# A change to a kernel

A Trainium2 kernel in raw Bass. Each change is traced through the code before it is run; then its result is given, and at the end why.

## The inputs

From the reference program:

~~~python
kernel_name = 'mk_seq_preln_d1_jaxref_r4_a655c6'
~~~

The reference program's inputs, by name, type and shape:

~~~text
L0_attn_x: float32 [4, 512, 512]
L0_attn_Wq: float32 [512, 512]
L0_attn_bq: float32 [512]
L0_attn_Wk: float32 [512, 512]
L0_attn_bk: float32 [512]
L0_attn_Wv: float32 [512, 512]
L0_attn_bv: float32 [512]
L0_attn_Wbeta: float32 [512, 4]
L0_attn_bbeta: float32 [4]
L0_attn_Walpha: float32 [512, 4]
L0_attn_balpha: float32 [4]
L0_ffn_gate_W_packed: int32 [4096, 256]
L0_ffn_gate_scales: float32 [4096, 16]
L0_ffn_up_W_packed: int32 [4096, 256]
L0_ffn_up_scales: float32 [4096, 16]
L0_ffn_down_W_packed: int32 [512, 2048]
L0_ffn_down_scales: float32 [512, 128]
~~~

## The kernel

This version passes the check below. Parts that the changes do not touch are left out, as marked.

~~~python
from contextlib import ExitStack
import concourse.bass as bass
from concourse import mybir
F32 = mybir.dt.float32
F16 = mybir.dt.float16
I32 = mybir.dt.int32
ALU = mybir.AluOpType
ACT = mybir.ActivationFunctionType
NT = 16
NG = 8
NI = NG * 16
XS = 2.0 ** 11
QS = 2.0 ** 10
WS = 2.0 ** 10
IS = 2.0 ** -2
LS = 2.0 ** 8
CODE = WS * 2.0 ** 14
GK = 0.7978845608028654
CUB = 0.044715
class Lane:
    def __init__(self, marks, sem):
        self.marks, self.sem, self.items, self.count = marks, sem, [], 0
    def do(self, fn, mark=None):
        if mark is not None:
            self.count += 1
            assert mark not in self.marks, mark
            self.marks[mark] = (self.sem, self.count)
        self.items.append((fn, mark))
    def load(self, fn, mark, sem, value):
        self.marks[mark] = (sem, value)
        self.items.append((fn, (sem,)))
    def need(self, *names):
        self.items.append((None, names))
    def emit(self, eng):
        seen = {}
        for fn, x in self.items:
            if fn is None:
                for name in x:
                    sem, value = self.marks[name]
                    if seen.get(sem.name, 0) < value:
                        eng.wait_ge(sem, value)
                        seen[sem.name] = value
                continue
            ins = fn(eng)
            if isinstance(x, tuple) and len(x) == 1 and not isinstance(x[0], str):
                ins.then_inc(x[0], 16)
            elif x is not None:
                ins.then_inc(self.sem, 1)
def block_kernel(nc, x, wqkv, bqk, bv, wab, bab, codes, scales, out):
    with ExitStack() as ctx:
        def sb(name, shape, dt):
            return ctx.enter_context(nc.sbuf_tensor(name, shape, dt))
        def sem(name):
            return ctx.enter_context(nc.semaphore(name))
        X1 = sb("X1", [128, NT, 512], F32)
        XT = sb("XT", [128, 2, 4, NT * 128], F16)
        WR0 = sb("WR0", [128, 2, 12, 512], F16)
        WR1 = sb("WR1", [128, 2, 12, 512], F16)
        REG = sb("REG", [128, 2, 2, 2048], F32)
        vv = sb("vv", [128, 4, 512], F32)
        raw = sb("raw", [128, 2, 512], I32)
        scl = sb("scl", [128, 2, 512], F32)
        tb = sb("tb", [128, 512], I32)
        wf = sb("wf", [128, 2, 512], F32)
        xh = sb("xh", [128, 2, 512], F32)
        dec = sb("dec", [128, 2, 512], F32)
        att = sb("att", [128, 512], F32)
        kwb = sb("kwb", [128, 512], F32)
        lau = sb("lau", [128, 2, 2, 512], F16)
        lau_t = sb("lau_t", [128, 64], F32)
        la_h = sb("la_h", [128, 2, 64], F16)
        lower_h = sb("lower_h", [128, 128], F16)
        st = sb("st", [128, 2, 512], F32)
        fw = sb("fw", [128, 2, 512], F32)
        ihl_s = sb("ihl_s", [128, 4, 2, 512], F16)
        junk = sb("junk", [128, 512], mybir.dt.bfloat16)
        ident = sb("ident", [128, 128], F32)
        upper = sb("upper", [128, 128], F32)
        lower = sb("lower", [128, 128], F32)
        ones = sb("ones", [128, 128], F32)
        bvb = sb("bvb", [128, 512], F32)
        babb = sb("babb", [128, 8], F32)
        bqk_s = sb("bqk_s", [128, 8], F32)
        wab_f = sb("wab_f", [128, 4, 8], F32)
        wab_h = sb("wab_h", [128, 2, 4, 8], F16)
        z = sb("z", [128, NT, 8], F32)
        sm = sb("sm", [128, 9, 64], F32)
        bst = sb("bst", [128, 2, 6], F32)
        mv = sb("mv", [128, 2, 2], F32)
        rs = sb("rs", [128, 2, 2], F32)
        half = sb("half", [128, 4], F32)
        kn_s = sb("kn_s", [128, 2, 5, 4], F32)
        WR = [WR0, WR1]
        wq = WR1[:, :, :, :].rearrange("p a m n -> p (a m n)").rearrange("p (a k n) -> p a k n", a=2, k=4)
        qT = REG[:, 0, :, :].rearrange("p b (h t) -> p b h t", h=4)
        kT = REG[:, 1, :, :].rearrange("p b (h t) -> p b h t", h=4)
        flat = REG[:, :, :, :].rearrange("p a b n -> p (a b n)")
        stage = WR0[:, :, :, :].rearrange("p a m n -> p (a m n)").bitcast(F32)
        wsrc = [stage[:, 2048 * j:2048 * j + 2048].rearrange("p (k n) -> p k n", k=4) for j in range(3)]
        ihl_r = flat[:, 0:2048].bitcast(F16).rearrange("p (s a t) -> p s a t", s=4, a=2)
        PS = [ctx.enter_context(nc.psum_tensor(f"ps{i}", [128, 512], F32)) for i in range(8)]
        s_pe, s_act, s_dve, s_pool = sem("s_pe"), sem("s_act"), sem("s_dve"), sem("s_pool")
        s_x = [sem(f"s_x{b}") for b in range(7)]
        s_w = [sem(f"s_w{j}") for j in range(3)]
        s_c = sem("s_c")
        s_d = [sem(f"s_d{k}") for k in range(2)]
        s_o = sem("s_o")
        marks = {}
        PE, AC, DV, PL = (Lane(marks, s) for s in (s_pe, s_act, s_dve, s_pool))
        SP = Lane(marks, None)
        def h4(ap):
            return ap.rearrange("p (h t) -> p h t", h=4)
        xv = x.rearrange("(b i p) d -> b p i d", b=4, p=128)
        wv = wqkv.rearrange("(k p) n -> k p n", p=128)
        def load_x(b):
            SP.load(lambda e: e.dma_start(X1[:, 4 * b:4 * b + 4, :], xv[b]), ("x", b), s_x[b], 16)
        def load_w(j):
            SP.load(lambda e: e.dma_start(wsrc[j], wv[:, :, 512 * j:512 * j + 512].rearrange("k p n -> p k n")),
                    ("w", j), s_w[j], 16)
        for T in range(4):
            SP.load(lambda e, T=T: e.dma_start(X1[:, T, :], xv[0, :, T, :]), ("xt", T), s_x[(0, 4, 5, 6)[T]], 16)
        load_w(1)
        for f in (lambda e: e.dma_start(wab_f[:, :, :], wab.rearrange("(k p) n -> p k n", p=128)),
                  lambda e: e.dma_start(bqk_s[:, :], bqk),
                  lambda e: e.dma_start(bvb[:, :], bv.broadcast_to([128, 512])),
                  lambda e: e.dma_start(babb[:, :], bab.broadcast_to([128, 8]))):
            SP.load(f, ("consts",), s_c, 64)
# ... lines 128 to 132 left out
        def load_chunk(k):
            s = k % 2
            if k >= 2:
                SP.need(("wf", k - 2, 1))
            SP.load(lambda e: e.dma_start(raw[:, s, :], codes[k // 6, k % 6]), ("raw", k), s_d[s], 32 * (k // 2 + 1))
            src = scales[k // 6, k % 6]
            rep = bass.AP(src.tensor, src.offset, [[512, 8], [0, 16], [1, 512]])
            SP.load(lambda e: e.dma_start(scl[:, s, :], rep), ("scl", k), s_d[s], 32 * (k // 2 + 1))
        PL.do(lambda e: e.memset(ident[:, :], 0.0), "z0")
        PL.do(lambda e: e.memset(ones[:, :], 1.0), "ones")
        PL.do(lambda e: e.memset(half[:, :], -0.5), "half")
        PL.need("half")
        PL.do(lambda e: e.affine_select(out=ident[:, :], in_=ident[:, :], compare_op=ALU.not_equal, fill=1.0,
                                        base=0, pattern=[[-1, 128]], channel_multiplier=1), "ident")
        PL.do(lambda e: e.affine_select(out=upper[:, :], in_=ones[:, :], compare_op=ALU.is_ge, fill=0.0,
                                        base=0, pattern=[[1, 128]], channel_multiplier=-1), "upper")
        PL.do(lambda e: e.affine_select(out=lower[:, :], in_=ones[:, :], compare_op=ALU.is_gt, fill=0.0,
                                        base=0, pattern=[[-1, 128]], channel_multiplier=1), "lower")
        PL.need("lower")
        PL.do(lambda e: e.tensor_scalar(lower_h[:, :], lower[:, :], 1.0, None, ALU.mult), "lower_h")
        ring = [0, 1, 5, 6, 7]
        freed = {bank: [] for bank in range(8)}
        turn_of = [0]
        def take(*released_by):
            bank = ring[turn_of[0] % len(ring)]
            turn_of[0] += 1
            PE.need(*freed[bank])
            freed[bank] = released_by
            return PS[bank]
        def norm_stats(tag, T, xt, pre):
            s = T % 2
            DV.need(*pre)
            DV.do(lambda e: e.bn_stats(bst[:, s, :], xt), (tag, "bs", T))
            DV.need((tag, "bs", T))
            DV.do(lambda e: e.bn_aggr(mv[:, s, :], bst[:, s, :]), (tag, "mv", T))
        def norm_scale(tag, T):
            s = T % 2
            PL.need((tag, "mv", T))
            PL.do(lambda e: e.tensor_scalar(rs[:, s, 0:1], mv[:, s, 1:2], 1e-5, XS ** -2, ALU.add, ALU.mult),
                  (tag, "ve", T))
            PL.need((tag, "ve", T))
            PL.do(lambda e: e.tensor_tensor(rs[:, s, 1:2], rs[:, s, 0:1], half[:, 0:1], ALU.pow), (tag, "rs", T))
        def norm_apply(tag, T, xt, war):
            s = T % 2
            DV.need((tag, "rs", T), *war)
            DV.do(lambda e: e.tensor_scalar(xh[:, s, :], xt, mv[:, s, 0:1], rs[:, s, 1:2], ALU.subtract, ALU.mult),
                  (tag, "xh", T))
        def turn(tag, T, strided):
# ... lines 181 to 196 left out
            def low():
                DV.need((tag, "hi", T))
                DV.do(lambda e: e.tensor_tensor(lo, h4(bank[:, :]), hi, ALU.subtract), (tag, "lo", T))
            return low
        XP = [(0, 0), (1, 0), (0, 1)]
        def logits(T):
            PE.need(("n1", "hi", T), ("n1", "lo", T), "wab")
            n = 0
            for kt in range(4):
                for xp, wp in XP:
                    PE.do(lambda e, kt=kt, xp=xp, wp=wp, n=n: e.matmul(
                        PS[4][:, 8 * T:8 * T + 8], XT[:, xp, kt, 128 * T:128 * T + 128], wab_h[:, wp, kt, :],
                        start=(n == 0), stop=(n == 11)), ("lg", T) if n == 11 else None)
                    n += 1
        def prep_ab():
            DV.need(("consts",))
            AC.need(("consts",))
            AC.do(lambda e: e.mul(wab_h[:, 0, :, :], wab_f[:, :, :], QS), "wab_hi")
            DV.need("wab_hi")
            DV.do(lambda e: e.scalar_tensor_tensor(wab_h[:, 1, :, :], wab_f[:, :, :], QS, wab_h[:, 0, :, :],
                                                   ALU.mult, ALU.subtract), "wab")
        def wprep(j):
            AC.need(("w", j))
            for k in range(4):
                src, hi = wsrc[j][:, k, :], wq[:, 0, k, 512 * j:512 * j + 512]
                AC.do(lambda e, hi=hi, src=src: e.mul(hi, src, QS), ("wqh", k, j))
            def low(ks=range(4)):
                DV.need(("w", j))
                for k in ks:
                    src, hi = wsrc[j][:, k, :], wq[:, 0, k, 512 * j:512 * j + 512]
                    lo = wq[:, 1, k, 512 * j:512 * j + 512]
                    DV.need(("wqh", k, j))
                    DV.do(lambda e, hi=hi, lo=lo, src=src: e.scalar_tensor_tensor(lo, src, QS, hi, ALU.mult,
                                                                                 ALU.subtract), ("wql", k, j))
            return low
        def dq_bits(k):
            s = k % 2
            DV.need(("raw", k), ("scl", k))
            DV.do(lambda e: e.scalar_tensor_tensor(raw[:, s, :], raw[:, s, :], 12, raw[:, s, :],
                                                   ALU.logical_shift_left, ALU.bitwise_or), ("dt", k))
            DV.need(("dt", k))
            DV.do(lambda e: e.tensor_scalar(tb[:, :], raw[:, s, :], 9, 0x0E000E00, ALU.logical_shift_left,
                                            ALU.bitwise_and), ("du", k))
            DV.do(lambda e: e.tensor_scalar(raw[:, s, :], raw[:, s, :], 12, -0x7FFF8000, ALU.logical_shift_left,
                                            ALU.bitwise_and), ("dv", k))
            DV.need(("dv", k))
            DV.do(lambda e: e.tensor_tensor(tb[:, :], tb[:, :], raw[:, s, :], ALU.bitwise_or), ("dw", k))
        u16 = tb[:, :].bitcast(F16)
        def dq_mul(k):
            s, g, c = k % 2, k // 6, k % 6
            DV.need(("dw", k))
            for nib in range(2):
                if k >= 1:
                    DV.need(("wlo", k - 1, nib))
                DV.do(lambda e, nib=nib: e.scalar_tensor_tensor(wf[:, nib, :], u16[:, nib::2], CODE, scl[:, s, :],
                                                                ALU.mult, ALU.mult), ("wf", k, nib))
                buf, m = WR[g % 2], 2 * c + nib
                AC.need(("wf", k, nib))
                if g == 0:
                    AC.need(*[("wql", kt, j) for kt in range(4) for j in range(3)])
                if g == 1:
                    AC.need(("v", "mm", 3, 3))
                if g >= 2:
                    AC.need(("dn", 4 * (g - 1) - 1, 3))
                AC.do(lambda e, nib=nib, buf=buf, m=m: e.copy(buf[:, 0, m, :], wf[:, nib, :]), ("whi", k, nib))
                PL.need(("whi", k, nib))
                PL.do(lambda e, nib=nib, buf=buf, m=m: e.tensor_tensor(buf[:, 1, m, :], wf[:, nib, :], buf[:, 0, m, :],
                                                                      ALU.subtract), ("wlo", k, nib))
        def qkv(b, kind, h):
            for T in range(4 * b, 4 * b + 4):
                PE.need(("n1", "hi", T), ("n1", "lo", T))
            j = "qkv".index(kind)
            bank = take((kind, b, h))
            n = 0
            for kt in range(4):
                PE.need(("wqh", kt, j), ("wql", kt, j))
                for xp, wp in XP:
                    xs = XT[:, xp, kt, 512 * b:512 * b + 512]
                    if kind == "v":
                        lhs, rhs = xs[:, 128 * h:128 * h + 128], wq[:, wp, kt, 1024:1536]
                    else:
                        o = (0 if kind == "q" else 512) + 128 * h
                        lhs, rhs = wq[:, wp, kt, o:o + 128], xs
                    PE.do(lambda e, lhs=lhs, rhs=rhs, n=n: e.matmul(bank[:, :], lhs, rhs, start=(n == 0), stop=(n == 11)),
                          (kind, "mm", b, h) if n == 11 else None)
                    n += 1
            f = 1.0 / (XS * QS)
            def post():
                (AC if kind == "q" else DV).need(("consts",))
                if kind == "v":
                    DV.need((kind, "mm", b, h))
                    if b >= 1:
                        DV.need(("yl", 4 * b + h - 4))
                    DV.do(lambda e: e.scalar_tensor_tensor(vv[:, h, :], bank[:, :], f, bvb[:, :], ALU.mult, ALU.add),
                          (kind, b, h))
                elif kind == "q":
                    AC.need((kind, "mm", b, h))
                    AC.do(lambda e: e.activation(qT[:, b % 2, h, :], bank[:, :], ACT.Identity, bias=bqk_s[:, h:h + 1],
                                                 scale=f), (kind, b, h))
                else:
                    DV.need((kind, "mm", b, h))
                    DV.do(lambda e: e.tensor_scalar(kT[:, b % 2, h, :], bank[:, :], f, bqk_s[:, 4 + h:5 + h],
                                                    ALU.mult, ALU.add), (kind, b, h))
            return post
        KQ = [(k, h) for h in range(4) for k in "kq"]
        def gates():
            zl = PS[4][:, 0:128].rearrange("p (t g) -> p t g", g=8)
            DV.need(("lg", NT - 1))
            DV.do(lambda e: e.scalar_tensor_tensor(
                z[:, :, :], zl, 1.0 / (XS * QS), babb[:, :].unsqueeze(1).broadcast_to([128, NT, 8]),
                ALU.mult, ALU.add), "z")
            za, zb = z[:, :, 0:4], z[:, :, 4:8]
            def S(i):
                return sm[:, i, :].rearrange("p (t h) -> p t h", h=4)
            DV.need("z")
            DV.do(lambda e: e.tensor_scalar(S(0), za, -1.0, 80.0, ALU.mult, ALU.min), "g0")
            DV.do(lambda e: e.scalar_tensor_tensor(S(1), zb, -1.0, zb, ALU.mult, ALU.min), "g1")
            AC.need("g1")
            AC.do(lambda e: e.activation(sm[:, 0, :], sm[:, 0, :], ACT.Exp), "g2")
            AC.do(lambda e: e.activation(sm[:, 1, :], sm[:, 1, :], ACT.Exp), "g3")
            DV.need("g3")
            DV.do(lambda e: e.tensor_scalar(sm[:, 0, :], sm[:, 0, :], 1.0, None, ALU.add), "g4")
            DV.do(lambda e: e.tensor_scalar(sm[:, 2, :], sm[:, 1, :], 1.0, None, ALU.add), "g5")
            DV.need("g5")
            DV.do(lambda e: e.reciprocal(sm[:, 0, :], sm[:, 0, :]), "g6")
            DV.do(lambda e: e.tensor_scalar(sm[:, 3, :], sm[:, 2, :], -1.0, None, ALU.add), "g7")
            DV.need("g7")
            DV.do(lambda e: e.tensor_scalar(sm[:, 0, :], sm[:, 0, :], 1e-6, None, ALU.add), "g8")
            DV.do(lambda e: e.tensor_scalar(sm[:, 4, :], sm[:, 3, :], 0.0, None, ALU.is_equal), "g9")
            DV.do(lambda e: e.tensor_scalar(sm[:, 3, :], sm[:, 3, :], 1e-9, None, ALU.max), "g10")
# ... lines 327 to 345 left out
        def gates_sum():
            PE.need("la", "z", "upper", "lower", "ones")
            for i, m in enumerate((upper, ones, lower)):
                PE.do(lambda e, i=i, m=m: e.matmul(PS[4][:, 64 * i:64 * i + 64], m[:, :], sm[:, 0, :],
                                                  start=True, stop=True), "cum" if i == 2 else None)
            AC.need("cum")
            AC.do(lambda e: e.activation(sm[:, 6:9, :], PS[4][:, 0:192].rearrange("p (a n) -> p a n", a=3), ACT.Exp),
                  "cd")
            DV.need("cd", "beta")
            DV.do(lambda e: e.tensor_tensor(sm[:, 8, :], sm[:, 8, :], sm[:, 5, :], ALU.mult), "w2b")
        LA, BETA, CD, TD, W2B = 0, 5, 6, 7, 8
        def small4(i, T):
            return sm[:, i, 4 * T:4 * T + 4]
        def decay(T):
            s = T % 2
            bank = take(("dec", T))
            PE.need("lower_h", ("lau", T))
            PE.do(lambda e: e.matmul(bank[:, :], lower_h[:, :], lau[:, s, 0, :], start=True, stop=False))
            PE.do(lambda e: e.matmul(bank[:, :], lower_h[:, :], lau[:, s, 1, :], start=False, stop=True), ("D", T))
            AC.need(("D", T))
            if T >= 2:
                AC.need(("attn", T - 2))
            AC.do(lambda e: e.activation(dec[:, s, :], bank[:, :], ACT.Exp, scale=1.0 / LS), ("dec", T))
        def decay_rows(T):
            PL.need("lal", "upper")
            if T >= 2:
                PL.need(("D", T - 2))
            for p in range(2):
                PL.do(lambda e, p=p: e.tensor_tensor(
                    h4(lau[:, T % 2, p, :]), upper[:, :].unsqueeze(1).broadcast_to([128, 4, 128]),
                    la_h[:, p, 4 * T:4 * T + 4].unsqueeze(2).broadcast_to([128, 4, 128]), ALU.mult),
                    ("lau", T) if p else None)
        def decay_mask(T):
            s = T % 2
            PL.need(("dec", T))
            PL.do(lambda e: e.affine_select(out=h4(dec[:, s, :]), in_=h4(dec[:, s, :]), compare_op=ALU.is_ge, fill=0.0,
                                            base=0, pattern=[[0, 4], [1, 128]], channel_multiplier=-1), ("mask", T))
# ... lines 383 to 423 left out
        def weigh_k(T, kn):
            c, s = T % 4, T % 2
            if c < 3:
                DV.need(("kn", T), ("w2", T), ("ss", T))
                if T >= 1:
                    DV.need(("dl", T - 1 if c else T - 2))
                DV.do(lambda e: e.tensor_tensor(h4(kwb[:, :]), h4(kn[:, :]),
                                                kn_s[:, s, 4, :].unsqueeze(2).broadcast_to([128, 4, 128]), ALU.mult),
                      ("kw", T))
        def weigh_s(T):
            s = T % 2
            DV.need(("S", T), ("decw", T))
            if T >= 1:
                DV.need(("yl", T - 1))
            DV.do(lambda e: e.tensor_tensor(att[:, :], PS[4][:, :], dec[:, s, :], ALU.mult), ("attn", T))
        def mid(T):
# ... lines 440 to 454 left out
            if c >= 1:
                yg = take(("x1", T))
                PE.need(("state", T - 1))
                for h in range(4):
                    PE.do(lambda e, h=h: e.matmul(yg[:, 128 * h:128 * h + 128],
                                                  qT[:, b % 2, h, 128 * c:128 * c + 128],
                                                  st[:, (T - 1) % 2, 128 * h:128 * h + 128], start=True, stop=True),
                          ("yg", T) if h == 3 else None)
            if c < 3:
                DV.need(("dl", T))
                if c == 0:
                    if T >= 4:
                        DV.need(("yg", T - 1))
                    DV.do(lambda e: e.tensor_copy(st[:, s, :], dl[:, :]), ("state", T))
                else:
                    DV.need(("state", T - 1))
                    if T >= 2 and c == 2:
                        DV.need(("yg", T - 1))
                    for h in range(4):
                        hs = slice(128 * h, 128 * h + 128)
                        DV.do(lambda e, h=h, hs=hs: e.scalar_tensor_tensor(
                            st[:, s, hs], st[:, 1 - s, hs], sm[:, TD, 4 * T + h:4 * T + h + 1], dl[:, hs],
                            ALU.mult, ALU.add), ("state", T) if h == 3 else None)
            DV.need(("yl", T))
            DV.do(lambda e: e.tensor_tensor(X1[:, T, :], X1[:, T, :], yl[:, :], ALU.add), ("yla", T))
            DV.need(("yla", T))
            if c >= 1:
                DV.need(("yg", T))
                for h in range(4):
                    hs = slice(128 * h, 128 * h + 128)
                    DV.do(lambda e, h=h, hs=hs: e.scalar_tensor_tensor(
                        X1[:, T, hs], yg[:, hs], sm[:, CD, 4 * T + h:4 * T + h + 1], X1[:, T, hs],
                        ALU.mult, ALU.add), ("x1", T) if h == 3 else None)
            else:
                marks[("x1", T)] = marks[("yla", T)]
            norm_stats("n2", T, X1[:, T, :], [("x1", T)])
        def tail_norm(T):
            war = [("n2", "t", T - 2)] if T >= 2 else [("n1", "t", NT - 2 + T)]
            norm_apply("n2", T, X1[:, T, :], war)
        def tail_turn(T):
            return turn("n2", T, True)
        def pair(i):
            return (PS[2], PS[3]) if i < 12 or i % 2 else (PS[4], PS[5])
        def upgate(i):
            g, b, j = i // 16, (i % 16) // 4, i % 4
            buf = WR[g % 2]
            pg, pu = pair(i)
            if i == 12:
                PE.need(("attn", NT - 1), *freed[5])
            elif i == 13:
                PE.need(("inter", 11))
            elif i >= 12:
                PE.need(("inter", i - 2))
            elif i >= 1:
                PE.need(("inter", i - 1))
            for T in range(4 * b, 4 * b + 4):
                PE.need(("n2", "hi", T), ("n2", "lo", T))
            for o, bank, name in ((0, pg, "gate"), (4, pu, "up")):
                for c in range(2):
                    for nib in range(2):
                        PE.need(("whi", 6 * g + o // 2 + c, nib), ("wlo", 6 * g + o // 2 + c, nib))
                n = 0
                for kt in range(4):
                    for xp, wp in XP:
                        PE.do(lambda e, bank=bank, o=o, kt=kt, xp=xp, wp=wp, n=n: e.matmul(
                            bank[:, :], buf[:, wp, o + kt, 128 * j:128 * j + 128], XT[:, xp, kt, 512 * b:512 * b + 512],
                            start=(n == 0), stop=(n == 11)), (name, i) if n == 11 else None)
                        n += 1
        GS = 1.0 / (XS * WS)
        def slot(i):
            n, j = i // 4, i % 4
            return ihl_r[:, j] if n >= 3 and n % 2 else ihl_s[:, j]
        def act_tile(i):
            s, n = i % 2, i // 4
            pg, pu = pair(i)
            w = fw[:, s, :]
            ih = slot(i)
            AC.need(("gate", i))
            if i >= 2:
                AC.need(("ilo", i - 2))
            AC.do(lambda e: e.activation(w, pg[:, :], ACT.Square, scale=CUB ** 0.5 * GS), ("sq", i))
            DV.need(("sq", i))
            DV.do(lambda e: e.scalar_tensor_tensor(w, w, 1.0, pg[:, :], ALU.add, ALU.mult), ("pp", i))
            AC.need(("pp", i))
            AC.do(lambda e: e.activation(w, w, ACT.Tanh, scale=GK * GS), ("tanh", i))
            DV.need(("tanh", i))
            DV.do(lambda e: e.scalar_tensor_tensor(w, w, 1.0, pg[:, :], ALU.add, ALU.mult), ("wg", i))
            DV.need(("wg", i), ("up", i))
            DV.do(lambda e: e.scalar_tensor_tensor(w, w, 0.5 * GS * GS * IS, pu[:, :], ALU.mult, ALU.mult),
                  ("inter", i))
            AC.need(("inter", i))
            before = n - 1 if n < 3 else (2 if n == 4 else (n - 2 if n > 4 else -1))
            if before >= 0:
                AC.need(("dn", before, 3))
            AC.do(lambda e: e.copy(ih[:, 0, :], w), ("ihi", i))
            lane = PL if 8 <= i < 15 and i != 11 else DV
            lane.need(("ihi", i))
            lane.do(lambda e: e.tensor_tensor(ih[:, 1, :], w, ih[:, 0, :], ALU.subtract), ("ilo", i))
        def down(n, tt):
            g, b = n // 4, n % 4
            T = 4 * b + tt
            buf = WR[g % 2]
            bank = take(("ev", n, tt))
            m = 0
            for j in range(4):
                k = 6 * g + 4 + j // 2
                ih = slot(4 * n + j)
                PE.need(("whi", k, j % 2), ("wlo", k, j % 2), ("ilo", 4 * n + j))
                for ip, wp in ((0, 0), (0, 1), (1, 0)):
                    PE.do(lambda e, j=j, ih=ih, ip=ip, wp=wp, m=m: e.matmul(
                        bank[:, :], ih[:, ip, 128 * tt:128 * tt + 128], buf[:, wp, 8 + j, :],
                        start=(m == 0), stop=(m == 11)), ("dn", n, tt) if m == 11 else None)
                    m += 1
            def gather():
                DV.need(("dn", n, tt))
                DV.do(lambda e: e.scalar_tensor_tensor(
                    X1[:, T, :], bank[:, :], 1.0 / (WS * IS), X1[:, T, :], ALU.mult, ALU.add), ("ev", n, tt))
            return gather
        nk = 0
        started = [0]
        def dequant_start(limit):
            if nk == started[0] and nk < min(limit, 48):
                dq_bits(nk)
                started[0] += 1
        def dequant_finish():
            nonlocal nk
            if nk < started[0]:
                dq_mul(nk)
                if nk + 2 < 48:
                    load_chunk(nk + 2)
                nk += 1
        def dequant(limit):
            dequant_start(limit)
            dequant_finish()
        for k in range(2):
            load_chunk(k)
        lows = {}
        items = [(0, k, h) for k in "kq" for h in range(4)] + [(0, "v", h) for h in range(3)] + [(1,) + KQ[0]]
        nxt = [(1,) + it for it in KQ[1:]]
        def stats1(T):
            norm_stats("n1", T, X1[:, T, :], [("xt", T) if T < 4 else ("x", T // 4)])
            norm_scale("n1", T)
        for T in range(4):
            stats1(T)
            if T >= 1:
                norm_apply("n1", T - 1, X1[:, T - 1, :], [("n1", "t", T - 3)] if T >= 3 else [])
                lows[T - 1] = turn("n1", T - 1, False)
            if T >= 2:
                lows[T - 2]()
# ... lines 604 to 611 left out
        stats1(4)
        for T in range(4, NT):
            if T + 1 < NT:
                stats1(T + 1)
            norm_apply("n1", T, X1[:, T, :], [("n1", "t", T - 2)])
# ... lines 617 to 630 left out
        posts = [qkv(*nxt.pop(0))]
        for T in range(NT - 4, NT):
            logits(T)
        posts.append(qkv(*nxt.pop(0)))
# ... lines 635 to 645 left out
        for f in posts:
            f()
        dequant_start(6)
        for T in range(NT):
            b, c = T // 4, T % 4
            i = T - 4
            fill = []
            if b == 0:
                for _ in range(-(-len(nxt) // (4 - c))):
                    fill.append(nxt.pop(0))
            elif b < 3:
                fill += [(b + 1,) + KQ[2 * c], (b + 1,) + KQ[2 * c + 1]]
            if T + 3 < NT:
                fill.append(((T + 3) // 4, "v", (T + 3) % 4))
            kn = head(T, (lambda: norm_scale("n2", T - 1)) if T >= 1 else (lambda: None))
            if T + 1 < NT:
                decay(T + 1)
                decay_mask(T + 1)
            if T + 2 < NT:
                decay_rows(T + 2)
            first = [qkv(*f) for f in fill[:2]]
            if not fill:
                upgate(i)
            low = tail_turn(T - 1) if T >= 1 else None
            if T >= 1:
# ... lines 671 to 677 left out
            rest = [qkv(*f) for f in fill[2:]]
            if i > 0 and i % 4 == 0:
                rest += [down(i // 4 - 1, tt) for tt in range(4)]
            for f in rest:
                f()
            if i >= 0:
                if fill:
                    upgate(i)
                act_tile(i)
            if T < 13:
                dequant_finish()
            mid(T)
            if T in (0, 1, 2, 4, 6):
                dequant_start(6)
        norm_scale("n2", NT - 1)
        dequant_start(12)
        dequant_finish()
        g0 = [down(2, tt) for tt in range(3)]
        tail_norm(NT - 1)
        low = tail_turn(NT - 1)
        g0.append(down(2, 3))
        dequant_start(12)
        low()
        for f in g0[:3]:
            f()
        dequant_finish()
        g0[3]()
        ring[:] = [0, 1, 6, 7]
        for i in range(12, NI + 4):
            n, j = i // 4, i % 4
            if i < NI:
                upgate(i)
            f = down(n - 1, j) if n >= 4 else None
            if i == 12:
                dequant_start(12)
            if i < NI:
                act_tile(i)
                if i < 20:
                    if i in (12, 13):
                        dequant_finish()
                    if i in (12, 15, 17):
                        dequant_start(12)
                    if i in (16, 18):
                        dequant_finish()
                elif i % 16 >= 5 and i % 2:
                    dequant(6 * (i // 16 + 2))
            if f:
                f()
        ov = out.rearrange("(t p) d -> t p d", p=128)
        for T in range(NT):
            SP.need(("ev", NI // 4 - 4 + T // 4, T % 4))
            SP.load(lambda e, T=T: e.dma_start(ov[T], X1[:, T, :]), ("out",), s_o, 16 * NT)
        SP.need(("out",))
        block = ctx.enter_context(nc.Block())
        @block.sync
        def _(eng):
            SP.emit(eng)
        @block.gpsimd
        def _(eng):
            PL.emit(eng)
        @block.scalar
        def _(eng):
            AC.emit(eng)
        @block.vector
        def _(eng):
            DV.emit(eng)
        @block.tensor
        def _(eng):
            PE.emit(eng)
def kernel(**inputs):
# ... lines 748 to 752 left out
    def gu_codes(w):
        return w[n].T.reshape(2, 128, 8, 512).transpose(2, 0, 1, 3)
    def gu_scales(w):
        return w[n].T.reshape(2, 8, 8, 512).transpose(2, 0, 1, 3)
    codes = np.concatenate([gu_codes(a["ffn_gate_W_packed"]), gu_codes(a["ffn_up_W_packed"]),
                            a["ffn_down_W_packed"].T.reshape(8, 2, 128, 512)], axis=1)
# ... lines 759 to 772 left out
    args = [nc.dram_tensor(k, v.shape, mybir.dt.from_np(v.dtype), kind="ExternalInput").ap() for k, v in arrays.items()]
    out = nc.dram_tensor("y", (2048, 512), F32, kind="ExternalOutput").ap()
    block_kernel(nc, *args, out)
    r = run(nc, [arrays], core_ids=[0])
    return r.results[0]["y"].reshape(4, 512, 512)
~~~

## The check

Each version is built for the chip and then run in the instruction-level simulator with its race detector on. The run must end, and the outputs must be finite and agree with the reference within bounds. A version can fail by a data race, a semaphore race, a deadlock, NaN or inf, wrong values, a read of memory that it has not written, or a refusal by the build. The simulator fills memory that was never written with NaN and refuses most reads of bytes that still belong to an earlier tile.

## Change 1, to the kernel above

~~~diff
--- before.py
+++ after.py
@@ -9,7 +9,7 @@
 NT = 16
 NG = 8
 NI = NG * 16
-XS = 2.0 ** 11
+XS = 2.0 ** 9
 QS = 2.0 ** 10
 WS = 2.0 ** 10
 IS = 2.0 ** -2
@@ -62,23 +62,12 @@
         scl = sb("scl", [128, 2, 512], F32)
         tb = sb("tb", [128, 512], I32)
         wf = sb("wf", [128, 2, 512], F32)
-        xh = sb("xh", [128, 2, 512], F32)
-        dec = sb("dec", [128, 2, 512], F32)
-        att = sb("att", [128, 512], F32)
-        kwb = sb("kwb", [128, 512], F32)
-        lau = sb("lau", [128, 2, 2, 512], F16)
         lau_t = sb("lau_t", [128, 64], F32)
         la_h = sb("la_h", [128, 2, 64], F16)
         lower_h = sb("lower_h", [128, 128], F16)
-        st = sb("st", [128, 2, 512], F32)
         fw = sb("fw", [128, 2, 512], F32)
         ihl_s = sb("ihl_s", [128, 4, 2, 512], F16)
         junk = sb("junk", [128, 512], mybir.dt.bfloat16)
-        ident = sb("ident", [128, 128], F32)
-        upper = sb("upper", [128, 128], F32)
-        lower = sb("lower", [128, 128], F32)
-        ones = sb("ones", [128, 128], F32)
-        bvb = sb("bvb", [128, 512], F32)
         babb = sb("babb", [128, 8], F32)
         bqk_s = sb("bqk_s", [128, 8], F32)
         wab_f = sb("wab_f", [128, 4, 8], F32)
@@ -90,11 +79,27 @@
         rs = sb("rs", [128, 2, 2], F32)
         half = sb("half", [128, 4], F32)
         kn_s = sb("kn_s", [128, 2, 5, 4], F32)
+        bigA = sb("bigA", [128, 3072], F32)
+        bigB = sb("bigB", [128, 2048], F32)
+        bigC = sb("bigC", [128, 1024], F32)
+        def two(ap):
+            return ap.rearrange("p (s n) -> p s n", s=2)
+        st, xh = two(bigA[:, 0:1024]), two(bigA[:, 1024:2048])
+        lau = bigA[:, 2048:3072].bitcast(F16).rearrange("p (s a n) -> p s a n", s=2, a=2)
+        dec, att, kwb = two(bigB[:, 0:1024]), bigB[:, 1024:1536], bigB[:, 1536:2048]
+        ident, upper, lower, ones = (bigC[:, 128 * j:128 * j + 128] for j in range(4))
+        bvb = bigC[:, 512:1024]
+        WRX = bigA[:, :].bitcast(F16).rearrange("p (g a s k n) -> p g a s k n", g=2, a=2, s=3, k=2)
+        R = [two(bigB[:, 512 * j:512 * j + 512]) for j in range(4)]
+        s5b, tS, ub = bigB[:, 0:256], bigB[:, 512:1024], two(bigB[:, 1024:2048])
+        wf2 = two(bigC[:, :])
+        TB = [REG[:, b % 2, b // 2, :].bitcast(F16).rearrange("p (a t k n) -> p a t k n", a=2, t=4, k=2)
+              for b in range(4)]
         WR = [WR0, WR1]
         wq = WR1[:, :, :, :].rearrange("p a m n -> p (a m n)").rearrange("p (a k n) -> p a k n", a=2, k=4)
         qT = REG[:, 0, :, :].rearrange("p b (h t) -> p b h t", h=4)
         kT = REG[:, 1, :, :].rearrange("p b (h t) -> p b h t", h=4)
-        flat = REG[:, :, :, :].rearrange("p a b n -> p (a b n)")
+        flat = vv[:, :, :].rearrange("p a n -> p (a n)")
         stage = WR0[:, :, :, :].rearrange("p a m n -> p (a m n)").bitcast(F32)
         wsrc = [stage[:, 2048 * j:2048 * j + 2048].rearrange("p (k n) -> p k n", k=4) for j in range(3)]
         ihl_r = flat[:, 0:2048].bitcast(F16).rearrange("p (s a t) -> p s a t", s=4, a=2)
@@ -262,6 +267,84 @@
                 PL.need(("whi", k, nib))
                 PL.do(lambda e, nib=nib, buf=buf, m=m: e.tensor_tensor(buf[:, 1, m, :], wf[:, nib, :], buf[:, 0, m, :],
                                                                       ALU.subtract), ("wlo", k, nib))
+        def tiles(ap, odd):
+            return ap.rearrange("p k (u e n) -> p k u e n", u=2, e=2)[:, :, :, odd, :]
+        def flat4(ap):
+            return ap.rearrange("p (k u n) -> p k u n", k=2, u=2)
+        def dq_up0(k):
+            s, buf = k % 2, WR[k // 6 % 2]
+            DV.need(("dw", k), ("wlo", k - 1, 0), ("wlo", k - 1, 1))
+            for nib in range(2):
+                DV.do(lambda e, nib=nib: e.scalar_tensor_tensor(wf[:, nib, :], u16[:, nib::2], CODE, scl[:, s, :],
+                                                                ALU.mult, ALU.mult), ("wf", k, nib))
+            src = tiles(wf[:, :, :], 0)
+            hi, lo = (tiles(buf[:, a, 4:6, :], 0) for a in range(2))
+            AC.need(("wf", k, 1), ("dn", 4 * (k // 6 - 1) - 1, 3))
+            AC.do(lambda e: e.copy(hi, src), ("whi", k, 0))
+            PL.need(("whi", k, 0))
+            PL.do(lambda e: e.tensor_tensor(lo, src, hi, ALU.subtract), ("wlo", k, 0))
+            marks[("whi", k, 1)], marks[("wlo", k, 1)] = marks[("whi", k, 0)], marks[("wlo", k, 0)]
+        def dq_up1(k):
+            s, buf = k % 2, WR[k // 6 % 2]
+            DV.need(("dw", k), ("wlo", k - 1, 0))
+            if k // 6 == 2:
+                DV.need(("n2", "t", NT - 1))
+            for nib in range(2):
+                DV.do(lambda e, nib=nib: e.scalar_tensor_tensor(wf2[:, nib, :], u16[:, nib::2], CODE, scl[:, s, :],
+                                                                ALU.mult, ALU.mult), ("wf", k, nib))
+            for nib in range(2):
+                AC.need(("wf", k, nib))
+                AC.do(lambda e, nib=nib: e.copy(buf[:, 0, 6 + nib, :], wf2[:, nib, :]), ("whi", k, nib))
+                PL.need(("whi", k, nib))
+                PL.do(lambda e, nib=nib: e.tensor_tensor(buf[:, 1, 6 + nib, :], wf2[:, nib, :], buf[:, 0, 6 + nib, :],
+                                                         ALU.subtract), ("wl1", k, nib))
+            a11, a21, a12, a22 = tiles(wf[:, :, :], 0), tiles(wf[:, :, :], 1), tiles(wf2, 0), tiles(wf2, 1)
+            PL.need(("tlo", 3, 3) if k == 15 else ("wlo", k - 6, 1))
+            PL.do(lambda e: e.tensor_tensor(flat4(tS), a11, a21, ALU.subtract), ("S3", k))
+            PL.need(("S3", k))
+            PL.do(lambda e: e.tensor_tensor(a21, a21, a22, ALU.add), ("S1", k))
+            PL.need(("S1", k))
+            PL.do(lambda e: e.tensor_tensor(a11, a21, a11, ALU.subtract), ("S2", k))
+            PL.need(("S2", k), ("wl1", k, 1))
+            PL.do(lambda e: e.tensor_tensor(a12, a12, a11, ALU.subtract), ("S4", k))
+        def dq_up2(k):
+            g = k // 6 % 2
+            a11, a21, a12 = tiles(wf[:, :, :], 0), tiles(wf[:, :, :], 1), tiles(wf2, 0)
+            def wide(a, j):
+                return WRX[:, g, a, j].rearrange("p k (u n) -> p k u n", u=2)
+            parts = [(a21, [tiles(WR[g][:, a, 4:6, :], 1) for a in range(2)]), (a11, [wide(a, 0) for a in range(2)]),
+                     (flat4(tS), [wide(a, 1) for a in range(2)]), (a12, [wide(a, 2) for a in range(2)])]
+            AC.need(("S4", k))
+            for j, (src, (hi, lo)) in enumerate(parts):
+                AC.do(lambda e, src=src, hi=hi: e.copy(hi, src), ("shi", k, j))
+                PL.need(("shi", k, j))
+                PL.do(lambda e, src=src, hi=hi, lo=lo: e.tensor_tensor(lo, src, hi, ALU.subtract),
+                      ("wlo", k, 1) if j == 3 else None)
+            marks[("wlo", k, 0)] = marks[("wlo", k, 1)]
+        def pair_sums(i):
+            b, j = (i - 16) // 3, (i - 16) % 3
+            quad = [(0, 0), (0, 256), (2, 0), (2, 256)]
+            if j == 0:
+                for T in range(4 * b, 4 * b + 4):
+                    PL.need(("n2", "lo", T))
+                PL.need(("yl", NT - 1), ("attn", NT - 1))
+                if b:
+                    PL.need(("tlo", b - 1, 3))
+                for q, (k, o) in enumerate(quad):
+                    hi, lo = (XT[:, a, k:k + 2, 512 * b + o:512 * b + o + 256] for a in range(2))
+                    PL.do(lambda e, q=q, hi=hi, lo=lo: e.tensor_tensor(R[q], hi, lo, ALU.add), ("R", b, q))
+            if j == 1:
+                for name, out, x, y, before in (("T1", 0, 1, 0, ("R", b, 3)), ("T3", 1, 3, 1, ("T1", b)),
+                                                ("T2", 3, 3, 0, ("T3", b)), ("T4", 2, 2, 3, ("T2", b))):
+                    PL.need(before)
+                    PL.do(lambda e, out=out, x=x, y=y: e.tensor_tensor(R[out], R[x], R[y], ALU.subtract), (name, b))
+            if j == 2:
+                AC.need(("T4", b), ("yg", NT - 1))
+                for t, q in enumerate((0, 3, 1, 2)):
+                    AC.do(lambda e, t=t, q=q: e.copy(TB[b][:, 0, t], R[q]), ("thi", b, t))
+                    PL.need(("thi", b, t))
+                    PL.do(lambda e, t=t, q=q: e.tensor_tensor(TB[b][:, 1, t], R[q], TB[b][:, 0, t], ALU.subtract),
+                          ("tlo", b, t))
         def qkv(b, kind, h):
             for T in range(4 * b, 4 * b + 4):
                 PE.need(("n1", "hi", T), ("n1", "lo", T))
@@ -520,15 +603,62 @@
                             bank[:, :], buf[:, wp, o + kt, 128 * j:128 * j + 128], XT[:, xp, kt, 512 * b:512 * b + 512],
                             start=(n == 0), stop=(n == 11)), (name, i) if n == 11 else None)
                         n += 1
+        def gate(i):
+            g, b, j = i // 16, (i % 16) // 4, i % 4
+            bank, buf = PS[2 + i % 2], WR[g % 2]
+            PE.need(*[("inter", 31)] if i < 34 else [("wg", i - 2)])
+            for c in range(2):
+                for nib in range(2):
+                    PE.need(("whi", 6 * g + c, nib), ("wlo", 6 * g + c, nib))
+            n = 0
+            for kt in range(4):
+                for xp, wp in XP:
+                    PE.do(lambda e, kt=kt, xp=xp, wp=wp, n=n: e.matmul(
+                        bank[:, :], buf[:, wp, kt, 128 * j:128 * j + 128], XT[:, xp, kt, 512 * b:512 * b + 512],
+                        start=(n == 0), stop=(n == 11)), ("gate", i) if n == 11 else None)
+                    n += 1
+        bank_of = {"P1": PS[4][:, 0:256], "P5": PS[5][:, 0:256], "P7": PS[0][:, 0:256], "P6": PS[1][:, 0:256],
+                   "P4": PS[5][:, 0:256], "P3": PS[4][:, 0:256], "P2": PS[4][:, 256:512]}
+        def up_set(m):
+            g, b, u = m // 8, m % 8 // 2, m % 2
+            buf = WR[g % 2]
+            e0, o0, t0 = 256 * u, 256 * u + 128, 512 * b
+            if m == 16:
+                PE.need(("inter", 30), *freed[0], *freed[1])
+            else:
+                PE.need(("C11", m - 1), ("C22", m - 1))
+            PE.need(("wlo", 6 * g + 2, 0), ("whi", 6 * g + 3, 1), ("wlo", 6 * g + 3, 1), ("tlo", b, 3))
+            def wide(s):
+                return lambda wp, kt: WRX[:, g % 2, wp, s, kt, 128 * u:128 * u + 128]
+            def left(k, o):
+                return lambda wp, kt: buf[:, wp, k + kt, o:o + 128]
+            def toks(k, o):
+                return lambda xp, kt: XT[:, xp, k + kt, t0 + o:t0 + o + 256]
+            def sums(t):
+                return lambda xp, kt: TB[b][:, xp, t, kt, :]
+            for name, w, x, after in (
+                    ("P1", left(4, e0), toks(0, 0), None),
+                    ("P5", left(4, o0), sums(0), None),
+                    ("P7", wide(1), sums(2), None),
+                    ("P6", wide(0), sums(1), None),
+                    ("P4", left(6, o0), sums(3), "s5"),
+                    ("P3", wide(2), toks(2, 256), "s1"),
+                    ("P2", left(6, e0), toks(2, 0), None)):
+                bank = bank_of[name]
+                if after:
+                    PE.need((after, m))
+                n = 0
+                for kt in range(2):
+                    for xp, wp in XP:
+                        PE.do(lambda e, bank=bank, w=w, x=x, kt=kt, xp=xp, wp=wp, n=n: e.matmul(
+                            bank, w(wp, kt), x(xp, kt), start=(n == 0), stop=(n == 5)), (name, m) if n == 5 else None)
+                        n += 1
         GS = 1.0 / (XS * WS)
         def slot(i):
             n, j = i // 4, i % 4
             return ihl_r[:, j] if n >= 3 and n % 2 else ihl_s[:, j]
-        def act_tile(i):
-            s, n = i % 2, i // 4
-            pg, pu = pair(i)
-            w = fw[:, s, :]
-            ih = slot(i)
+        def gelu(i, pg):
+            w = fw[:, i % 2, :]
             AC.need(("gate", i))
             if i >= 2:
                 AC.need(("ilo", i - 2))
@@ -539,17 +669,57 @@
             AC.do(lambda e: e.activation(w, w, ACT.Tanh, scale=GK * GS), ("tanh", i))
             DV.need(("tanh", i))
             DV.do(lambda e: e.scalar_tensor_tensor(w, w, 1.0, pg[:, :], ALU.add, ALU.mult), ("wg", i))
-            DV.need(("wg", i), ("up", i))
-            DV.do(lambda e: e.scalar_tensor_tensor(w, w, 0.5 * GS * GS * IS, pu[:, :], ALU.mult, ALU.mult),
-                  ("inter", i))
+            DV.need(("wg", i))
+        def inter(i, pu):
+            w = fw[:, i % 2, :]
+            DV.do(lambda e: e.scalar_tensor_tensor(w, w, 0.5 * GS * GS * IS, pu, ALU.mult, ALU.mult), ("inter", i))
+        def inter_parts(i):
+            n = i // 4
+            w = fw[:, i % 2, :]
+            ih = slot(i)
             AC.need(("inter", i))
             before = n - 1 if n < 3 else (2 if n == 4 else (n - 2 if n > 4 else -1))
             if before >= 0:
                 AC.need(("dn", before, 3))
+            if n == 3:
+                AC.need(("yl", NT - 1))
             AC.do(lambda e: e.copy(ih[:, 0, :], w), ("ihi", i))
             lane = PL if 8 <= i < 15 and i != 11 else DV
             lane.need(("ihi", i))
             lane.do(lambda e: e.tensor_tensor(ih[:, 1, :], w, ih[:, 0, :], ALU.subtract), ("ilo", i))
+        def act_tile(i):
+            pg, pu = pair(i)
+            gelu(i, pg)
+            DV.need(("up", i))
+            inter(i, pu[:, :])
+            inter_parts(i)
+        def up_tiles(m):
+            ee, oo = 2 * m, 2 * m + 1
+            if m == 16:
+                AC.need(("tlo", 3, 3))
+            else:
+                AC.need(("inter", oo - 2), ("inter", ee - 2))
+            u2, u3 = ub[:, 0, 256:512], ub[:, 1, 256:512]
+            for name, after, dst in (("s1", "P1", ub[:, 0, 0:256]), ("s5", "P5", s5b)):
+                AC.need((after, m))
+                AC.do(lambda e, dst=dst, src=bank_of[after]: e.copy(dst, src), (name, m))
+            for name, after, dst, x, y in (
+                    ("U2", [("s1", m), ("P6", m)], u2, ub[:, 0, 0:256], bank_of["P6"]),
+                    ("U3", [("U2", m), ("P7", m)], u3, u2, bank_of["P7"]),
+                    ("U4", [("U3", m), ("s5", m)], u2, u2, s5b),
+                    ("C21", [("U3", m), ("P4", m)], ub[:, 1, 0:256], u3, bank_of["P4"]),
+                    ("C22", [("C21", m)], u3, u3, s5b),
+                    ("C12", [("U4", m), ("P2", m)], u2, u2, bank_of["P3"]),
+                    ("C11", [("s1", m), ("P2", m)], ub[:, 0, 0:256], ub[:, 0, 0:256], bank_of["P2"])):
+                DV.need(*after)
+                DV.do(lambda e, dst=dst, x=x, y=y: e.tensor_tensor(dst, x, y, ALU.add), (name, m))
+                if name == "C22":
+                    DV.need(("C22", m))
+                    inter(oo, ub[:, 1, :])
+            DV.need(("C12", m), ("C11", m))
+            inter(ee, ub[:, 0, :])
+            inter_parts(oo)
+            inter_parts(ee)
         def down(n, tt):
             g, b = n // 4, n % 4
             T = 4 * b + tt
@@ -579,7 +749,10 @@
         def dequant_finish():
             nonlocal nk
             if nk < started[0]:
-                dq_mul(nk)
+                if nk >= 12 and nk % 6 in (2, 3):
+                    (dq_up0 if nk % 6 == 2 else dq_up1)(nk)
+                else:
+                    dq_mul(nk)
                 if nk + 2 < 48:
                     load_chunk(nk + 2)
                 nk += 1
@@ -703,26 +876,48 @@
         dequant_finish()
         g0[3]()
         ring[:] = [0, 1, 6, 7]
-        for i in range(12, NI + 4):
+        def dequant_ahead(r):
+            base = 6 * (r // 8 + 1)
+            if r % 8 == 6 and base < 48:
+                dq_up2(base + 3)
+            elif r % 8 in (0, 2, 3, 4, 5, 7):
+                dequant(48)
+        for i in range(12, 32):
             n, j = i // 4, i % 4
-            if i < NI:
-                upgate(i)
+            upgate(i)
             f = down(n - 1, j) if n >= 4 else None
             if i == 12:
                 dequant_start(12)
-            if i < NI:
-                act_tile(i)
-                if i < 20:
-                    if i in (12, 13):
-                        dequant_finish()
-                    if i in (12, 15, 17):
-                        dequant_start(12)
-                    if i in (16, 18):
-                        dequant_finish()
-                elif i % 16 >= 5 and i % 2:
-                    dequant(6 * (i // 16 + 2))
+            act_tile(i)
+            if i in (12, 13):
+                dequant_finish()
+            if i in (12, 15, 17):
+                dequant_start(12)
+            if i in (16, 18):
+                dequant_finish()
+            if 16 <= i < 28:
+                pair_sums(i)
+            if i >= 20 and i % 2:
+                dequant_ahead(i // 2)
             if f:
                 f()
+        ring[:] = [6, 7]
+        for m in range(16, NI // 2):
+            ee, oo = 2 * m, 2 * m + 1
+            n = ee // 4
+            gate(ee)
+            gate(oo)
+            f = down(n - 1, ee % 4)
+            up_set(m)
+            h = down(n - 1, oo % 4)
+            gelu(ee, PS[2])
+            gelu(oo, PS[3])
+            f()
+            up_tiles(m)
+            dequant_ahead(m)
+            h()
+        for j in range(4):
+            down(NI // 4 - 1, j)()
         ov = out.rearrange("(t p) d -> t p d", p=128)
         for T in range(NT):
             SP.need(("ev", NI // 4 - 4 + T // 4, T % 4))
~~~

### Trace

1. Hunks in order.
 - `XS` goes from 2^11 to 2^9.
 - Twelve buffers become views of `bigA`, `bigB` and `bigC`. New views over the same bytes are `WRX`, `R`, `s5b`, `tS`, `ub` and `wf2`. `TB` lies over `REG`; `ihl_r` moves from `REG` to `vv`.
 - New: `dq_up0/1/2`, `pair_sums`, `gate`, `up_set` (PS0, 1, 4, 5), `up_tiles`. `act_tile` is split.
 - `dequant_finish` dispatches; the main loop becomes i=12..31 and then m=16..63, with ring [6, 7].

2. Space. `bigA` 12288 B = st 4096 + xh 4096 + lau 4096. `bigB` 8192 = dec 4096 + att 2048 + kwb 2048. `bigC` 4096 = four times 512 + bvb 2048. There is no growth. `WRX` has 6144 fp16 = 2·2·3·2·256, and `TB[b]` has 4096 = 2·4·2·256. Shapes close.

3. Is the algebra right? Let rows be even/odd output tiles, A11/A21 kt 0-1, A12/A22 kt 2-3. `pair_sums` has R0=B11, R1=B12, R2=B21, R3=B22. T1: R0=B12-B11. T3: R1=B22-B12. T2: R3=B22-T1. T4: R2=B21-T2, the negative of the usual T4. Copy order (0,3,1,2) gives TB slots T1,T2,T3,T4. Weights: tS=A11-A21=S3; a21=A21+A22=S1; a11=S1-A11=S2; a12=A12-S2=S4. `up_set` pairs P5=S1·T1, P7=S3·T3, P6=S2·T2, P4=A22·(-T4), P3=S4·B22, P2=A12·B21, P1=A11·B11. U2=P1+P6, U3=U2+P7, C21=U3+P4 (sign agrees), C22=U3+P5, C12=U2+P5+P3, C11=P1+P2. All correct.

4. Weight slots. `tiles` splits 512 as (u, e, 128), matching `e0 = 256 * u` and `o0 = e0 + 128`. A11 is in m=4,5 even, S1 in the odd half (part 0 of `dq_up2`), A12/A22 in m=6,7, S2/S3/S4 in `WRX` 0/1/2 at 128u. Each is written before `PE.need(("wlo", 6g+2, 0), ..., ("wlo", 6g+3, 1), ("tlo", b, 3))` is met; the hi parts are covered because PL waited for each `shi`.

5. Chunk count. Starts and finishes up to T=12 give nk=6. After the loop two finishes give 8; i=12, 13, 16, 18 give 12. Then i=21 (r=10) chunk 12, 23: 13, 25: 14 (`dq_up0`), 27: 15 (`dq_up1`), 29: `dq_up2(15)`, 31: 16; m=16: 17; m=17 nothing; m=18: 18. Middle: m=22 `dq_up2(21)`, 23: 22, 24: 23. Last: r//8=7 has base 48, so the guard stops `dq_up2`; m=56 does chunk 47. `gate(32)` needs 12, 13 and `down(8, ..)` at m=18 needs 16, 17: in time.

6. Can the overwriting of WR come early, now that the limit is 48? Chunk 12 waits `("dn", 3, 3)`, issued at i=19. Chunk 18 at m=18 waits `("dn", 7, 3)`, issued at m=17. `dq_up1` has no dn wait, but AC passed it in chunks k-3..k-1. The same AC wait protects `WRX`, as P6, P7 and P3 of the old group precede that dn on PE.

7. `bigB`. R is written after `("yl", NT - 1), ("attn", NT - 1)`, so att and dec are dead; kwb's last reader is the PE product of T=14, earlier in PE order. tS is R[1]: S3 for k=15 waits `("tlo", 3, 3)`, from pair_sums(27), placed before dequant_ahead(13). ub and s5b: m=16 waits the same mark, later m wait both inters of m-1. Later S3 waits `("wlo", k - 6, 1)`, after AC's and PL's reads of tS.

8. `bigC`. wf2 covers ident and the masks. DV waits `("n2", "t", NT - 1)` for k=15; every printed use of these constants is before that transpose. Later, `("wlo", k - 1, 0)` comes after all of PL's uses of wf2, and those followed AC's.

9. `bigA`. First `WRX` write is `shi` of k=15 after S4. S4 follows `wf` of 15, which followed n2 t 15 (xh dead), and tlo 3,3, whose thi waited `("yg", NT - 1)` (st dead). lau's last reader D 15 is earlier on PE.

10. `REG` and `vv`. thi of b=0 waits yg 15, after which q and k are unused in the printed lines. `head` and part of `mid` are left out. ihl_r for n=3 waits `("yl", NT - 1)`; the last reader of vv is that product. ilo follows ihi.

11. wf in place. S3 reads a11/a21; S1 waits S3; S2 waits S1; S4 waits S2 and wl1 1. Chunk 16's `dq_mul` waits wlo 15, set by the last part. `dq_up0` waits both wlo of k-1. `load_chunk(k+2)` needs `("wf", k, 1)`, which both new functions mark. Aliased marks are assigned while building, before `emit` looks them up, and no `do` repeats them.

12. PSUM, m=16. PS4/5 were used by pair(30): inter 30 waited; PS0/1 by `*freed`. s1 reads PS4 while PE writes PS5, 0, 1; P4 waits s5 before writing PS5; P3 waits s1 before PS4. Does C12 read PS4 while P2 writes its other half? It needs `("P2", m)`: no. C11 too. P3's and P2's starts clear the bank's bits, but each group is finished before the next. The Trainium skill's PSUM page says only bits, not data, are cleared. At m=17, P1 waits C11 and C22 of 16, past every read. Gates wait inter 31 first, then wg i-2, the last reader of PS2/3.

13. DV chain. Each add takes one PSUM operand at most. U4 overwrites u2 after U3; C22 overwrites u3 after C21 and had s5 from U4's wait; both inters wait C22 / C12, C11, and wg at the end of `gelu`.

14. Deadlock? PE at m: gates, down, P1, P5, P7, P6, wait s5, rest, down. AC reaches s5 after both gelus, which need gates and DV only; DV's f() needs the down issued before `up_set`. h() waits the down after P2, which needs only s1, s5. Ring [6, 7]: the next takes wait ev of m-1, which DV reaches. ihi at n=9 waits dn 7,3, issued at m=17. No cycle.

15. Range. T4 sums four values; with XS=512 and normalised x near 5 that is about 10000, below fp16's limit. All uses of XS printed scale together (`norm_scale`, f, `gates`, GS).

16. Operand legality. GpSimd touches SBUF only; APs have at most three free dims; matmul outputs of `up_set` are 256 wide in one bank. Bitcasts at nonzero offsets are word-aligned.

17. Nothing found fails. The riskiest access is `wf2`/`WRX` over constants and state, closed by `DV.need(("n2", "t", NT - 1))` and the tlo 3,3 wait. Forecast: a pass, with residual risk in left-out lines.

Verdict before the run: it passes the check (chance of passing: 87 in 100).

### Result

The version passed the check.

## Why change 1 passed

A near version failed with a data race:

~~~text
PsumBankConflict: PSUM bank conflict (core 0): DVE READ(ps4) and the earlier PE WRITE(ps4) both use PSUM bank 4, partitions 0-31, and nothing orders them: the earlier instruction is PE instruction #2401 and engine DVE is only synchronized with PE instructions through #2383.
Prior Instruction I-8485 :  PE Matmult out=[dt.float32@ps4_set+256:[[512, 128], [1, 256]]] in=[dt.float16@XT_set+6144:[[16384, 128], [1, 256]], dt.float16@WR0_set+9728:[[12288, 128], [1, 128]]] start_tensor_calc=False stop_tensor_calc=True tile_size=(128, 128) tile_position=(0, 0)  update:S[s_pe]++1
[cut]
~~~

From that version to this one (the hunks that bear on the fault; one other is left out):

~~~diff
--- before.py
+++ after.py
@@ -618,6 +618,6 @@
                         start=(n == 0), stop=(n == 11)), ("gate", i) if n == 11 else None)
                     n += 1
-        ua, ub2, uc, uc2 = (PS[j][:, o:o + 256] for j in (4, 5) for o in (0, 256))
-        ud = PS[0][:, 0:256]
+        bank_of = {"P1": PS[4][:, 0:256], "P5": PS[5][:, 0:256], "P7": PS[0][:, 0:256], "P6": PS[1][:, 0:256],
+                   "P4": PS[5][:, 0:256], "P3": PS[4][:, 0:256], "P2": PS[4][:, 256:512]}
         def up_set(m):
             g, b, u = m // 8, m % 8 // 2, m % 2
@@ -625,5 +625,5 @@
             e0, o0, t0 = 256 * u, 256 * u + 128, 512 * b
             if m == 16:
-                PE.need(("inter", 30), *freed[0])
+                PE.need(("inter", 30), *freed[0], *freed[1])
             else:
                 PE.need(("C11", m - 1), ("C22", m - 1))
@@ -637,12 +637,13 @@
             def sums(t):
                 return lambda xp, kt: TB[b][:, xp, t, kt, :]
-            for name, bank, w, x, after in (
-                    ("P1", ua, left(4, e0), toks(0, 0), None),
-                    ("P5", ud, left(4, o0), sums(0), None),
-                    ("P7", uc, wide(1), sums(2), None),
-                    ("P6", ua, wide(0), sums(1), "s1"),
-                    ("P3", ud, wide(2), toks(2, 256), "s5"),
-                    ("P4", uc2, left(6, o0), sums(3), None),
-                    ("P2", ub2, left(6, e0), toks(2, 0), None)):
+            for name, w, x, after in (
+                    ("P1", left(4, e0), toks(0, 0), None),
+                    ("P5", left(4, o0), sums(0), None),
+                    ("P7", wide(1), sums(2), None),
+                    ("P6", wide(0), sums(1), None),
+                    ("P4", left(6, o0), sums(3), "s5"),
+                    ("P3", wide(2), toks(2, 256), "s1"),
+                    ("P2", left(6, e0), toks(2, 0), None)):
+                bank = bank_of[name]
                 if after:
                     PE.need((after, m))
@@ -700,15 +701,15 @@
                 AC.need(("inter", oo - 2), ("inter", ee - 2))
             u2, u3 = ub[:, 0, 256:512], ub[:, 1, 256:512]
-            for name, after, dst, src in (("s1", "P1", ub[:, 0, 0:256], ua), ("s5", "P5", s5b, ud)):
+            for name, after, dst in (("s1", "P1", ub[:, 0, 0:256]), ("s5", "P5", s5b)):
                 AC.need((after, m))
-                AC.do(lambda e, dst=dst, src=src: e.copy(dst, src), (name, m))
+                AC.do(lambda e, dst=dst, src=bank_of[after]: e.copy(dst, src), (name, m))
             for name, after, dst, x, y in (
-                    ("U2", [("s1", m), ("P6", m)], u2, ub[:, 0, 0:256], ua),
-                    ("U3", [("U2", m), ("P7", m)], u3, u2, uc),
+                    ("U2", [("s1", m), ("P6", m)], u2, ub[:, 0, 0:256], bank_of["P6"]),
+                    ("U3", [("U2", m), ("P7", m)], u3, u2, bank_of["P7"]),
                     ("U4", [("U3", m), ("s5", m)], u2, u2, s5b),
-                    ("C12", [("U4", m), ("P3", m)], u2, u2, ud),
-                    ("C21", [("U3", m), ("P4", m)], ub[:, 1, 0:256], u3, uc2),
+                    ("C21", [("U3", m), ("P4", m)], ub[:, 1, 0:256], u3, bank_of["P4"]),
                     ("C22", [("C21", m)], u3, u3, s5b),
-                    ("C11", [("s1", m), ("P2", m)], ub[:, 0, 0:256], ub[:, 0, 0:256], ub2)):
+                    ("C12", [("U4", m), ("P2", m)], u2, u2, bank_of["P3"]),
+                    ("C11", [("s1", m), ("P2", m)], ub[:, 0, 0:256], ub[:, 0, 0:256], bank_of["P2"])):
                 DV.need(*after)
                 DV.do(lambda e, dst=dst, x=x, y=y: e.tensor_tensor(dst, x, y, ALU.add), (name, m))
@@ -901,5 +902,5 @@
             if f:
                 f()
-        ring[:] = [1, 6, 7]
+        ring[:] = [6, 7]
         for m in range(16, NI // 2):
             ee, oo = 2 * m, 2 * m + 1
~~~

The weakest place is PSUM bank sharing inside `up_set`, where PE keeps writing while ACT and DVE collect products. `bank_of` puts P6 in `PS[1]` and P7 in `PS[0]`, so U2 and U3 read banks that receive no later product of that set. PS4 takes P3 and P2 only after `s1`, and its DVE readers C12 and C11 both follow `("P2", m)`. PS5 takes P4 only after `s5`, and C21 follows P4. The next set waits `("C11", m - 1), ("C22", m - 1)`.

In the near version U2 read `ua` in PS4 after P6, while P2 wrote `ub2`, the other half of PS4. The message's output, `ps4_set+256`, fits P2's last matmul. With six matmuls per product, #2401 less 18 is #2383, the end of P6, so the DVE read is likely U2; the message does not name it. U3 reading `uc` against P4 writing `uc2` in PS5 had the same shape (that pair is not reported). Bank 1 had to leave the ring, and `*freed[1]` covers its earlier user.

The deciding rule is in the message and the PSUM skill page: two engines need ordering per bank and quadrant, disjoint columns included.

On a chip. No chip run of this version is shown, and a pass in the simulator leaves that open.

The trace in hindsight. The forecast was right. Step 12 decided it: it took PS4's two halves as one bank and closed C12 with `("P2", m)`; it did not spell out that U2 and U3 are safe because PS1 and PS0 get no later product in the set.

Step 1 is false in "Twelve buffers become views": eleven do (xh, dec, att, kwb, lau, st, ident, upper, lower, ones, bvb). The recounted chunk schedule, byte sums, and Winograd signs hold.

Steps 7 to 10 rest partly on left-out lines of `head`, `mid` and `turn` for the last readers of kwb, the constants, REG and vv. The pass settles those doubts, and the deadlock and range doubts, for the simulator only.

To carry over. When partial products share PSUM banks by halves, check for each DVE or ACT read whether PE may still write any column of that bank in the same quadrant, and require an order between the two, such as a wait on the last such write and a wait by PE on the read before it writes there again, or a separate bank or quadrant.
